# A change to a kernel

A Trainium2 kernel in raw Bass. Each change is traced through the code before it is run; then its result is given, and at the end why.

## The inputs

From the reference program:

~~~python
kernel_name = 'mk_gps_d2_gnn_r8_9a125d'
~~~

The reference program's inputs, by name, type and shape:

~~~text
x: float32 [384, 1024]
src: int32 [6144]
dst: int32 [6144]
edge_type_5: int32 [6144]
L0_gnn_edge_type_weights: float32 [4]
L0_gnn_wq: float32 [1024, 1024]
L0_gnn_bq: float32 [1024]
L0_gnn_wk: float32 [1024, 1024]
L0_gnn_bk: float32 [1024]
L0_gnn_wv: float32 [1024, 1024]
L0_gnn_bv: float32 [1024]
L0_gnn_wiq: float32 [1024, 1024]
L0_gnn_biq: float32 [1024]
L0_gnn_wik: float32 [1024, 1024]
L0_gnn_bik: float32 [1024]
L0_gnn_wiv: float32 [1024, 1024]
L0_gnn_biv: float32 [1024]
L0_gnn_wo: float32 [1024, 1024]
L0_gnn_bo: float32 [1024]
L0_mix_Wq: float32 [1024, 512]
L0_mix_Wk: float32 [1024, 512]
L0_mix_Wv: float32 [1024, 512]
L0_mix_Wo: float32 [512, 1024]
L0_mix_bo: float32 [1024]
L0_ffn_w1: float32 [512, 1024]
L0_ffn_b1: float32 [512]
L0_ffn_w2: float32 [1024, 512]
L0_ffn_b2: float32 [1024]
L1_gnn_W1: float32 [1024, 512]
L1_gnn_b1: float32 [512]
L1_gnn_Wg: float32 [4, 1024, 1]
L1_gnn_bg: float32 [4, 1]
L1_mix_Wq: float32 [1024, 1024]
L1_mix_bq: float32 [1024]
L1_mix_Wk: float32 [1024, 1024]
L1_mix_bk: float32 [1024]
L1_mix_Wv: float32 [1024, 1024]
L1_mix_bv: float32 [1024]
L1_mix_Wp: float32 [1024, 1024]
L1_mix_bp: float32 [1024]
L1_ffn_gate_W: float32 [1024, 8]
L1_ffn_W1: float32 [8, 1024, 256]
L1_ffn_b1: float32 [8, 256]
L1_ffn_W2: float32 [8, 256, 1024]
L1_ffn_b2: float32 [8, 1024]
~~~

## The kernel

This version passes the check below. Parts that the changes do not touch are left out, as marked.

~~~python
import concourse.bass as bass
from concourse import mybir
import math
from contextlib import ExitStack
F32 = mybir.dt.float32
F32R = mybir.dt.float32r
BF16 = mybir.dt.bfloat16
F16 = mybir.dt.float16
I32 = mybir.dt.int32
U32 = mybir.dt.uint32
ALU = mybir.AluOpType
ACT = mybir.ActivationFunctionType
X = mybir.AxisListType.X
P = 128
N = 384
NT = N // P
D = 1024
KD = D // P
H0, DH = 16, 64
HID = 512
KH = HID // P
E = 6144
EC = E // P
NTYPE = 4
HOPS = 4
EXPERTS, EHID = 8, 256
HALF = 512
EPS = 1e-5
CLIP = 1e-5
ROUND = 12582912.0
NO_EDGE = -1.0e30
LATER = 4096.0
GROUPS = EC // 4
LATE, BEHIND = 5, 9
RAW, RING, AHEAD = 3, 4, 3
TILED = RING
ROWS = {}
_at = 0
for _n, _l in (("biv", D), ("bo", D), ("mix_bo", D), ("ffn_b1", HID), ("ffn_b2", D), ("gnn_b1", HID),
               ("wg0", D), ("bk", D), ("wg1", D), ("bv", D), ("wg2", D), ("bq", D), ("wg3", D), ("bp", D)):
    ROWS[_n] = (_at, _l)
    _at += _l
ROW_ORDER = list(ROWS)
ROW_SLOTS = 3
def whole(*names):
    return {n: (slot, ((n, 0, ROWS[n][1]),)) for n, slot in names}
LOADS = {**whole(("biv", 0), ("ffn_b1", 1), ("gnn_b1", 2), ("wg0", 0)),
         "bqk0": (1, (("bq", 0, HALF), ("bk", 0, HALF))), **whole(("wg1", 2), ("bv", 0), ("wg2", 1)),
         "bqk1": (2, (("bq", HALF, D), ("bk", HALF, D))), **whole(("wg3", 1))}
COLS = {"v1": 0, "q1": 8, "k1": 16, "q2": 24, "k2": 32, "e1": 40}
def schedule():
    steps, units = [], []
    def unit(name, i):
        steps.append(("unit", len(units), name, i))
        units.append((name, i))
    def run(name, a, b):
        for i in range(a, b):
            unit(name, i)
    steps.append(("transpose", "xn1"))
    first = [("v1", i) for i in range(KD)] + [("mk", i) for i in range(4)] + [("v2", i) for i in range(8)] + [("mv", i) for i in range(4)]
    for n, u in enumerate(first):
        unit(*u)
# ... lines 63 to 73 left out
    steps.append(("mix0_qT", (0, 1)))
    run("q1", 6, 7)
    steps.append(("mix0_qT", (2, 3)))
    run("q1", 7, 8)
    steps.append(("mix0_out", (0, 1)))
    run("k1", 0, 1)
    steps.append(("mix0_out", (2, 3)))
    run("k1", 1, 4)
    steps.append(("ffn_abs", 0))
    run("k1", 4, 5)
    steps.append(("ffn_mean", 0))
    run("k1", 5, 7)
    steps.append(("degree",))
    steps.append(("w_cast", 0))
    run("k1", 7, 8)
    steps.append(("norm",))
    unit("k2", 0)
    unit("q2", 0)
    steps.append(("first_k", "q2", 1))
    steps.append(("scores", 0))
    steps.append(("scores", 1))
    steps.append(("exps", 0))
    steps.append(("normalise", 0))
    unit("k2", 1)
    steps.extend([("probs", 0), ("exps", 1), ("normalise", 1)])
    unit("q2", 1)
    steps.append(("attend", 0))
    unit("q2", 2)
    steps.append(("scores", 2))
    for h in range(1, H0):
        steps.append(("probs", h))
        if h + 1 < H0:
            steps.append(("exps", h + 1))
            steps.append(("normalise", h + 1))
        odd = h % 2 == 1 and h // 2 + 2 < KD
# ... lines 109 to 126 left out
    def tiled(name, c, t, a=0, b=TILED):
        return ("tile", name, c, t, a, b)
# ... lines 129 to 138 left out
                  ("h_factor", 2), ("square", 2), ("xn3_T", 0), ("x_out", 1), ("h_round", 2), ("h_T", 2),
                  ("h_ev", 2), ("xn3_hi", 0), ("ffn_o", 2)])
    run("g1", 0, 4)
    steps.extend([("xn3_lo", 0), tiled("g1", 0, 0, 0, 2), ("x_norm", 1),
                  ("ahead_lo",), ("ahead_lo",), ("x_out", 2), ("xn3_T", 1), tiled("g1", 0, 0, 2, 4), ("xn3_hi", 1),
                  ("xn3_lo", 1), tiled("g1", 0, 1, 0, 2), ("x_norm", 2), ("xn3_T", 2), tiled("g1", 0, 1, 2, 4),
                  ("xn3_hi", 2), ("xn3_lo", 2), ("g1_out", 0), tiled("g1", 0, 2, 0, 2), tiled("g1", 0, 2, 2, 4),
                  ("g1_out", 1), ("ahead",), ("ahead",), ("g1_out", 2)])
    def exps(name, c, *tiles):
        return [("soft_exp", name, c, t) for t in tiles]
    def ends(name, c, *tiles):
        return [("soft_end", name, c, t) for t in tiles]
    after = {1: [("hop_dot", 0)], 3: [("hop_row", 0), ("hop_mul", 0)], 4: [("hop_msg", 0), *exps("q", 0, 0)],
             5: [*exps("q", 0, 1), *ends("q", 0, 0)], 6: [("hop_sum", 0), *exps("q", 0, 2), *ends("q", 0, 1), ("hop_dot", 1)],
             7: ends("q", 0, 2), 8: [("hop_row", 1), *exps("k", 0, 0), ("hop_mul", 1)],
             9: [("hop_msg", 1), *exps("k", 0, 1), *ends("k", 0, 0)],
             10: [("queries", 0), *exps("k", 0, 2), *ends("k", 0, 1)],
             11: [("hop_sum", 1), ("queries", 1), *ends("k", 0, 2)], 12: [("hop_dot", 2)],
             14: [("context", 0), ("hop_row", 2), ("hop_mul", 2)], 15: [("hop_msg", 2), ("y", 0, 0)],
             16: [("y", 0, 2), *exps("q", 1, 0), ("hop_sum", 2)],
             17: [*exps("q", 1, 1), *ends("q", 1, 0), ("transpose_y", 0), ("hop_dot", 3)],
             18: [*exps("q", 1, 2), *ends("q", 1, 1)],
             19: [("transpose_y", 1), *ends("q", 1, 2), ("hop_row", 3), ("hop_mul", 3)], 20: [("hop_msg", 3), *exps("k", 1, 0)],
             21: [("queries", 2), *exps("k", 1, 1), *ends("k", 1, 0)], 22: [*exps("k", 1, 2), *ends("k", 1, 1), ("hop_sum", 3)],
             23: [("queries", 3), *ends("k", 1, 2)]}
    n = 0
    for c in range(2):
        for name in ("q", "k", "v"):
            for i in range(4 * c, 4 * c + 4):
                unit(name, i)
                n += 1
                steps.extend(after.get(n, []))
    run("wp", 0, 1)
    steps.extend([("part", 0, 1, "wp", 4), ("context", 1)])
# ... lines 173 to 205 left out
def evacuation_order(steps):
    steps = list(steps)
    for n in range(len(steps) - 1):
        if steps[n][0] == "scores" and steps[n][1] > 1 and steps[n + 1][0] == "unit":
            steps[n], steps[n + 1] = steps[n + 1], steps[n]
    n = steps.index(("scores", 2))
    steps[n - 1], steps[n] = steps[n], steps[n - 1]
    return steps
STEPS, UNITS = schedule()
EVAC_STEPS = evacuation_order(STEPS)
UNIT_OF = {u: n for n, u in enumerate(UNITS)}
FEATURE_MAJOR = {"v1": "xn1", "mk": "xn1", "q1": "xn1", "k1": "xn1", "q2": "q1", "k2": "k1", "e1": "xn4"}
NODE_MAJOR = {"v2": ("v1", 4), "mv": ("xn1", 4), "mq": ("xn1", 4), "wo": ("o", 6), "g1": ("xn3", 4), "k": ("xn3", 4),
              "v": ("xn3", 4), "q": ("xn3", 4), "wp": ("y", 4), "e2": ("h", 8)}
STAGGERED = (("wp", 1), ("e2", 1))
BY_TILE = (("wo", 1), ("g1", 0))
def by_tile(name, i):
    per = NODE_MAJOR[name][1] if name in NODE_MAJOR else 1
    return (name, i // per) in BY_TILE and i % per >= per - TILED
def held(name, i):
    return by_tile(name, i) and (name, i) != ("wo", 12 - TILED)
IN_PARTS = {("wp", 4): 1, ("wp", 1): 2, ("wp", 5): 2}
def plan_banks():
    uses, fulls, where = [0] * 8, [0] * 8, {}
    def product(name, bank, unit=None):
        uses[bank] += 1
        if unit is None:
            fulls[bank] += 1
            where[name] = (bank, uses[bank], None, fulls[bank])
        else:
            where[name] = (bank, uses[bank], "unit", unit + 1)
    single = group = 0
    for s in STEPS:
        kind = s[0]
        if kind == "unit":
            _, u, name, i = s
            if name in FEATURE_MAJOR:
                if name in ("v1", "mk"):
                    product(f"{name}.{i}", i % 3, u)
                elif name in ("q2", "k2"):
                    product(f"{name}.{i}", {("k2", 0): 1, ("k2", 1): 1, ("q2", 0): 4, ("q2", 2): 1}.get((name, i), 0), u)
                else:
                    product(f"{name}.{i}", i % 6 if name == "e1" else single % 6, u)
                    single += 1
            else:
                per = NODE_MAJOR[name][1]
                if i % per == 0:
                    for t in range(NT):
                        b = {("wo", 0): (0, 6, 1), ("e2", 0): (4, 5, 0), ("e2", 8): (1, 2, 3)}.get((name, i), tuple(range(
                            3 * (group % 2), 3 * (group % 2) + 3)))[t]
                        product(f"{name}.{i // per}.{t}", b, UNIT_OF[(name, i + per - 1)] if t == NT - 1 else None)
                    group += 1
        elif kind == "edges":
            q = s[1] + s[2]
            if q < GROUPS and (s[2] or q == 0):
                product(f"keys.{q}", 7 - q % 2)
        elif kind == "transpose":
            for k in range(KD):
                product(f"{s[1]}.{k}", (0, 6, 1, 2, 3, 4, 5, 7)[k] if s[1] == "xn1" else k)
        elif kind == "transpose_y":
            for k in range(2 * s[1], 2 * s[1] + 2):
                product(f"y.{k}", 6 + k % 2)
        elif kind == "degree":
            product("degree", 7)
        elif kind == "norm":
            product("norm", 7)
        elif kind == "mix0_kT":
            for t in s[1]:
# ... lines 274 to 301 left out
        elif kind == "xn3_T":
            for b in range(2):
                product(f"xn3.{s[1]}.{b}", 6 + b)
        elif kind == "hop_row":
            product(f"ai.{s[1]}", 3 * (group % 2) + 2)
        elif kind == "hop_sum":
# ... lines 308 to 327 left out
WHERE = plan_banks()
SOFTMAXES = (("mq", 0), ("q", 0), ("k", 0), ("q", 1), ("k", 1))
def sub_no(name, c, t):
    return NT * SOFTMAXES.index((name, c)) + t + 1
def gps_kernel(nc, weights, x_in, edges, rows, cols, tiny, w1_in, w2_in, gate_in, eb2_in, out):
    with ExitStack() as ctx:
        def sem(name):
            return ctx.enter_context(nc.semaphore(name))
        base = (nc.sbuf_base + 63) // 64 * 64
        fence = ctx.enter_context(nc.sbuf_tensor("fence", [P, (nc.sbuf_usable_end - nc.sbuf_base) // 4 - 16], F32))
        del fence
        def at(name, shape, dt, kib):
            return nc.alloc_sbuf_tensor_at(name, shape, dt, offset=base + int(kib * 1024))
# ... lines 341 to 347 left out
        mask = at("mask", [P, NT, N], F32, MASK)
        count = at("count", [P, NT, N], F32, CNT)
        def pair(name, chunks, width, kib):
            return at(name, [P, 2, chunks, width], F32R, kib)
        TT = {"xn1": pair("xn1T", KD, N, R0), "v1": pair("v1T", KD, N, R1), "q1": pair("q1T", KD, N, R1),
# ... lines 353 to 355 left out
        xn1 = at("xn1_nat", [P, NT, D], F32, R2 + 10)
        edge_i = at("edge_i", [P, 3, EC], I32, R2)
        edge_f = at("edge_f", [P, 3, EC], F32, R2 + 1)
        key = at("key", [P, EC], F32, R3)
        four0 = at("four0", [P, EC], F32, R2 + 2.25)
        cls = at("cls", [P, EC], F32, R2 + 2.5)
        flat = at("flat", [P, EC], F32, R3 + 0.25)
        spare = at("spare", [P, EC], F32, R3 + 0.5)
        beyond = at("beyond", [P, 4], F32, R3 + 0.75)
        beyond_i = at("beyond_i", [P, 4], I32, R3 + 0.78125)
        same = at("same", [P, 2, 4 * P], F32, R3 + 2)
        later = at("later", [P, 7 * P], F32, R3 + 6)
        chosen = at("chosen", [P, EC], F32, R2 + 8)
        key_part = at("key_part", [P, 2, EC], F16, R3 + 1)
        v2f = at("v2f", [P, NT, D], F32, AT + 18)
        v2 = at("v2", [P, 2, NT, D], F32R, R2)
# ... lines 372 to 460 left out
        total = at("total", [P, EC], F32, SMALL + 4.25)
        def table(name):
            return nc.dram_tensor(name, (N * N + 4 * P, 1), F32, kind="Internal").ap()
        def tiles_of(tab):
            return tab[0:N * N].rearrange("(t p m) o -> p t (m o)", p=P, m=N)
        mask_table, count_table = table("mask_table"), table("count_table")
        bank = [ctx.enter_context(nc.psum_tensor(f"bank{b}", [P, 512], F32)) for b in range(8)]
# ... lines 468 to 485 left out
        scattered, summed = sem("scattered"), sem("summed")
        ln_stats, ln_rstd, nat_ready = sem("ln_stats"), sem("ln_rstd"), sem("nat_ready")
        xn1_ready, xn4_ready = sem("xn1_ready"), sem("xn4_ready")
        counted, dis_ready = sem("counted"), sem("dis_ready")
# ... lines 490 to 507 left out
        aij_ready, msg_f, msg_ready = sem("aij_ready"), sem("msg_f"), sem("msg_ready")
# ... lines 509 to 519 left out
        def f(ap):
            return ap.bitcast(F32)
        def out_of(name):
            return bank[WHERE[name][0]]
        def wait_bank(pe, name):
            b, n, _, _ = WHERE[name]
            if n > 1:
                pe.wait_ge(bank_emptied[b], n - 1)
        def wait_full(eng, name):
            b, _, by, n = WHERE[name]
            eng.wait_ge(unit_done if by else bank_full[b], n)
        def full(ins, name):
            ins.then_inc(bank_full[WHERE[name][0]], 1)
        def wait_emptied(eng, name):
            b, n, _, _ = WHERE[name]
            eng.wait_ge(bank_emptied[b], n)
        def emptied(ins, name):
            ins.then_inc(bank_emptied[WHERE[name][0]], 1)
        def wait_unit(eng, name, i):
            eng.wait_ge(unit_done, UNIT_OF[(name, i)] + 1)
        def wait_split(eng, u):
            eng.wait_ge(unit_split, u + 1)
        def row_slot(name):
            slot, landed = LOADS[name][0], 0
            for n, (at_, parts) in LOADS.items():
                landed += 16 * len(parts) * (at_ == slot)
                if n == name:
                    return slot, landed
        def wait_row(eng, name):
            slot, n = row_slot(name)
            eng.wait_ge(row_landed[slot], n)
        def row(name, a=0, b=None):
            return row_sb[:, row_slot(name)[0], a:sum(q - p for _, p, q in LOADS[name][1]) if b is None else b]
        def bcast(ap, shape):
            return ap.unsqueeze(len(shape) - 1).to_broadcast(shape)
        def soft_tile(name, c, t):
            if name == "mq":
                return mqn[:, t]
            return qf[:, t, c * HALF:(c + 1) * HALF] if name == "q" else kf[:, t]
        def heads(ap):
            return ap.rearrange("p (h d) -> p h d", d=DH)
# ... lines 561 to 565 left out
            def load_row(name, free=None):
                if free:
                    free()
                slot, at_ = LOADS[name][0], 0
                for n, a, b in LOADS[name][1]:
                    o = ROWS[n][0]
                    sp.dma_start(row_sb[:, slot, at_:at_ + b - a],
                                 rows[o + a:o + b].partition_broadcast(P)).then_inc(row_landed[slot], 16)
                    at_ += b - a
# ... lines 575 to 625 left out
        def _(pool):
            pn = [0]
            def link(ins):
                pn[0] += 1
                ins.then_inc(p_chain, 1)
                pool.wait_ge(p_chain, pn[0])
# ... lines 632 to 640 left out
            def power(dst, src, scale, n):
                link(pool.tensor_scalar(dst, src, scale, EPS, ALU.mult, ALU.add))
                return pool.tensor_tensor(dst, dst, minus_half[:, 0:n], ALU.pow)
            def norm_power():
                for t in range(NT):
                    pool.wait_ge(ln_stats, NT * lns[0] + t + 1)
                    ins = pool.tensor_tensor(rstd[:, t:t + 1], var[:, t:t + 1], minus_half[:, 0:1], ALU.pow)
                    if lns[0] in (0, 2) and t < NT - 1:
                        link(ins)
                        ins = pool.tensor_scalar(shift[:, 1, t:t + 1], mv[:, t, 0:1], rstd[:, t:t + 1], -1.0, ALU.mult, ALU.mult)
                    ins.then_inc(ln_rstd, 1)
                lns[0] += 1
            def add_row(name, t, dst):
                o, n = ROWS[name]
                return pool.dma_start(dst[:, t], rows[o:o + n].partition_broadcast(P), accum_op=ALU.add)
            def scatter(tab, n, src, **how):
                return pool.indirect_dma_start(tab[:, :], bass.IndirectOffsetOnAxis(ap=place[:, n:n + 1].bitcast(U32), axis=0),
                                               src, None, **how)
            lns = [0]
            norm_power()
            link(pool.memset(mask[:], 8 * NO_EDGE))
            pool.dma_start(tiles_of(mask_table), mask[:]).then_inc(mask_clear, 16)
            link(pool.memset(later[:], LATER))
            pool.affine_select(out=later[:], in_=later[:], compare_op=ALU.is_gt, fill=1.0, base=-3 * P,
                               pattern=[[1, 7 * P]], channel_multiplier=-1).then_inc(consts, 1)
            link(pool.iota(beyond_i[:], pattern=[[P, 4]], base=N * N, channel_multiplier=1))
            pool.tensor_copy(beyond[:], beyond_i[:]).then_inc(consts, 1)
            for t in range(NT):
                ins = pool.iota(place[:, EC + t:EC + t + 1], pattern=[[1, 1]], base=t * P * (N + 1), channel_multiplier=N + 1)
                if t:
                    ins.then_inc(consts, 1)
            link(pool.memset(count[:], 0.0))
            pool.dma_start(tiles_of(count_table), count[:]).then_inc(count_clear, 16)
            for s in STEPS:
                if s == ("edges", 0, 0):
                    pool.wait_ge(consts, 7)
                    pool.wait_ge(count_clear, 16)
                    for q in range(GROUPS):
                        pool.wait_ge(placed, q + 1)
                        if q:
                            pool.wait_ge(summed, 16 * 4 * q)
                        for c in range(4 * q, 4 * q + 4):
                            scatter(count_table, c, total[:, c:c + 1], compute_op=ALU.add).then_inc(summed, 16)
                        if q == 0:
                            pool.wait_ge(mask_clear, 16)
                            pool.wait_ge(w8_ready, 1)
                            for t in range(NT):
                                scatter(mask_table, EC + t, w8[:, 2, NTYPE - 1:NTYPE]).then_inc(scattered, 16)
                            pool.wait_ge(valued, 1)
                        pool.wait_ge(scattered, 16 * (NT + 4 * q))
                        for c in range(4 * q, 4 * q + 4):
                            scatter(mask_table, c, value[:, c:c + 1]).then_inc(scattered, 16)
                    pool.wait_ge(summed, 16 * EC)
                    pool.dma_start(count[:], tiles_of(count_table)).then_inc(counted, 16)
                    pool.wait_ge(scattered, 16 * (NT + EC))
                    pool.dma_start(mask[:], tiles_of(mask_table)).then_inc(mask_ready, 16)
                if s[:2] == ("transpose", "xn4"):
                    lns[0] += 1
                    norm_power()
                if s[0] == "in_stats":
                    t = s[1]
                    pool.wait_ge(in_var, t + 1)
                    link(pool.tensor_scalar(power_in[:, t:t + 1], mv[:, t, 1:2], 1.0 + EPS, EPS * EPS, ALU.mult, ALU.add))
                    pool.tensor_tensor(q_s[:, 1, t:t + 1], power_in[:, t:t + 1], minus_half[:, 0:1], ALU.pow).then_inc(in_power, 1)
                    pool.wait_ge(b2_landed, 16 * NT)
                    pool.dma_start(base2[:, t], base1[:, t], accum_op=ALU.add).then_inc(base2_ready[t], 16)
# ... lines 707 to 712 left out
                    pool.wait_ge(ln_stats, NT + t + 1)
                    link(pool.tensor_tensor(rstd[:, t:t + 1], var[:, t:t + 1], minus_half[:, 0:1], ALU.pow))
                    pool.tensor_scalar(shift[:, 1, t:t + 1], mv[:, t, 0:1], rstd[:, t:t + 1], -1.0, ALU.mult,
                                       ALU.mult).then_inc(ln_rstd, 1)
                if s[0] == "unit" and s[2] == "k2":
                    for r in range(2):
                        if r:
                            wait_emptied(pool, f"k2.{s[3]}")
                        else:
                            pool.wait_ge(k_half, s[3] + 1)
                        own, other = slice(64 * r, 64 * r + 64), slice(64 - 64 * r, 128 - 64 * r)
                        pool.dma_start(f(kcat[other, r]), f(kcat[own, r])).then_inc(k_twice, 16)
                if s[0] == "degree":
                    wait_emptied(pool, "degree")
                    pool.tensor_tensor(dis[:, 1], dis[:, 0], minus_half[:, 0:NT], ALU.pow).then_inc(dis_ready, 1)
                if s[0] == "attend" and s[1] == H0 - 1:
                    pool.wait_ge(x_landed, 16)
                    for t in range(NT):
                        add_row("bo", t, base1).then_inc(bo_added, 16)
                    pool.wait_ge(bo_added, 16 * NT)
                    for t in range(NT):
                        add_row("mix_bo", t, base1).then_inc(base1_ready, 16)
                if s == ("g1_out", NT - 1):
                    for t in range(NT):
                        wait_emptied(pool, f"g1.0.{t}")
# ... lines 738 to 760 left out
        def _(act):
            hi, split = [0], [0]
            def hi_part(dst, src, name=None, bias=0.0):
                if name:
                    wait_full(act, name)
                act.activation(dst, src, ACT.Identity, bias=bias).then_inc(act_hi, 1)
                hi[0] += 1
                if name:
                    hi_at[name] = hi[0]
            def split_unit(u):
                act.wait_ge(raw_landed[u % RAW], 16 * (u // RAW + 1))
                if u >= RING:
                    act.wait_ge(unit_done, u - RING + 1)
                act.activation(w_hi[:, u % RING], raw[:, u % RAW], ACT.Copy).then_inc(hi_split, 1)
            def split_up_to(u):
                for n in range(split[0], min(u + 1, len(UNITS))):
                    split_unit(n)
                    split[0] = n + 1
            def chunk_hi(tname, k, name, col=None):
                b = 0.0 if col is None else bias[:, col:col + 1]
                hi_part(TT[tname][:, 0, k], out_of(name)[:, 0:N], name, b)
            def expert(i):
                wait_full(act, f"e1.{i}")
                if i >= 2:
                    act.wait_ge(h_scaled, 2 * (i - 2) + 2)
                emptied(act.activation(hf[:, i % 2], out_of(f"e1.{i}")[:, 0:N], ACT.Relu,
                                       bias=bias[:, COLS["e1"] + i:COLS["e1"] + i + 1]), f"e1.{i}")
                act.wait_ge(h_scaled, 2 * i + 1)
                hi_part(TT["h_a" if i < KD else "h_b"][:, 0, i % KD], hf[:, i % 2])
            def soft_exp(name, c, t):
                n, nh = sub_no(name, c, t), HALF // DH
                dst = soft_tile(name, c, t)
                src = out_of(f"{name}.{c}.{t}")[:] if name == "mq" else dst
                act.wait_ge(q_max, n)
                if n > NT:
                    act.wait_ge(q_ready, n - NT)
                for j in range(nh):
                    hs = slice(j * DH, (j + 1) * DH)
                    act.activation(dst[:, hs], src[:, hs], ACT.Exp, bias=h8[:, t, j:j + 1],
                                   accum_out=k8[:, t, j:j + 1]).then_inc(q_exp, 1)
# ... lines 801 to 805 left out
            for s in EVAC_STEPS:
# ... lines 807 to 830 left out
                if kind == "unit":
# ... lines 832 to 841 left out
                    if name in ("q2", "k2"):
# ... lines 843 to 845 left out
                        for r in range(2):
                            hs = slice(64 * r, 64 * r + 64)
                            dst = qcat[hs, i % 2, r] if name == "q2" else kcat[hs, r, 0]
                            hi_part(dst, out_of(f"{name}.{i}")[hs, 0:N], f"{name}.{i}",
                                    bias[hs, COLS[name] + i:COLS[name] + i + 1])
                    if name == "mk":
                        act.wait_ge(mk_max, i + 1)
                        emptied(act.activation(ekT[:, i], out_of(f"mk.{i}")[:, 0:N], ACT.Exp, bias=mk_s[:, 0, i:i + 1],
                                               accum_out=mk_s[:, 1, i:i + 1]), f"mk.{i}")
                    if name in NODE_MAJOR and i % NODE_MAJOR[name][1] == NODE_MAJOR[name][1] - 1:
                        c = i // NODE_MAJOR[name][1]
# ... lines 857 to 885 left out
                if kind == "mix0_kT":
                    act.wait_ge(placed, GROUPS)
                    for t in s[1]:
                        hi_part(mkn[:, 0, t], out_of(f"kn.{t}")[:], f"kn.{t}")
# ... lines 890 to 1034 left out
        def _(dve):
            vn, hi, split, late = [0], [0], [0], []
            def link(ins):
                vn[0] += 1
                ins.then_inc(v_chain, 1)
                dve.wait_ge(v_chain, vn[0])
            def note(ins):
                vn[0] += 1
                ins.then_inc(v_chain, 1)
            def noted():
                dve.wait_ge(v_chain, vn[0])
            def lo_part(dst, src, hi_ap, name=None, col=None):
                hi[0] += 1
                dve.wait_ge(act_hi, hi[0])
                if col is None:
                    ins = dve.tensor_tensor(dst, src, f(hi_ap), ALU.subtract)
                else:
                    ins = dve.scalar_tensor_tensor(dst, src, bias[:, col:col + 1], f(hi_ap), ALU.add, ALU.subtract)
                if name:
                    emptied(ins, name)
                return ins
            def split_unit(u):
                dve.wait_ge(hi_split, u + 1)
                dve.tensor_tensor(w_lo[:, u % RING], raw[:, u % RAW], f(w_hi[:, u % RING]),
                                  ALU.subtract).then_inc(unit_split, 1)
            def split_up_to(u):
                for n in range(split[0], min(u + 1, len(UNITS))):
                    split_unit(n)
                    split[0] = n + 1
            def chunk_lo(tname, k, name, col=None):
                t = TT[tname]
                lo_part(t[:, 1, k], out_of(name)[:, 0:N], t[:, 0, k], name, col)
            lns = [0]
            def half_stats(src, t, c):
                note(dve.bn_stats(stats[:, t, c], src[:, t, c * HALF:(c + 1) * HALF]))
            def tile_stats(t):
                noted()
                note(dve.bn_aggr(mv[:, t], stats[:, t]))
                noted()
                dve.tensor_scalar(var[:, t:t + 1], mv[:, t, 1:2], EPS, None, ALU.add).then_inc(ln_stats, 1)
                lns[0] += 1
            def layer_norm(src, dst, t):
                n = (lns[0] - 1) // NT * NT + t + 1
                dve.wait_ge(ln_rstd, n)
                dve.wait_ge(ln_stats, n)
                dve.tensor_scalar(dst[:, t], src[:, t], mv[:, t, 0:1], rstd[:, t:t + 1], ALU.subtract,
                                  ALU.mult).then_inc(nat_ready, NT)
# ... lines 1082 to 1109 left out
            def quant_rows(q, t, least):
                one = slice(t, t + 1)
                link(dve.tensor_scalar(q[:, 3, one], q[:, 2, one], least, 1.0 / 127.0, ALU.max, ALU.mult))
                link(dve.reciprocal(q[:, 5, one], q[:, 3, one]))
            def quant_back(q, w, t):
                one = slice(t, t + 1)
                note(dve.scalar_tensor_tensor(q[:, 6, one], q[:, 3, one], w_s[:, 1, w:w + 1], q[:, 1, one], ALU.mult, ALU.mult))
            def wo_out(c, t):
                pr = f"wo.{c}.{t}"
                sl = slice(c * HALF, (c + 1) * HALF)
                dve.wait_ge(base1_ready, 16 * NT)
                wait_full(dve, pr)
                emptied(dve.tensor_tensor_reduce(out=base1[:, t, sl], in0=out_of(pr)[:], in1=base1[:, t, sl],
                                                 scale=1.0, scalar=-3.0e38, op0=ALU.add, op1=ALU.max,
                                                 accum_out=span[:, 0, c, t:t + 1]), pr)
                wait_emptied(dve, pr)
                half_stats(base1, t, c)
            def wo_min(c, t):
                note(dve.tensor_reduce(span[:, 1, c, t:t + 1], base1[:, t, c * HALF:(c + 1) * HALF], X, ALU.min))
            def expert_split(i):
                e = i // 2
                tile = TT["h_a"] if i < KD else TT["h_b"]
                wait_emptied(dve, f"e1.{i}")
                if i % 2 == 0:
                    wait_full(dve, f"cw.{e}")
                dve.tensor_tensor(hf[:, i % 2], hf[:, i % 2], out_of(f"cw.{e}")[:, 0:N], ALU.mult).then_inc(h_scaled, 1)
                dve.wait_ge(h_scaled, 2 * i + 1)
                hi[0] += 1
                dve.wait_ge(act_hi, hi[0])
                dve.tensor_tensor(tile[:, 1, i % KD], hf[:, i % 2], f(tile[:, 0, i % KD]), ALU.subtract).then_inc(h_scaled, 1)
            def dead_edges(q, first=0, end=4):
                pr = f"keys.{q}"
                wait_full(dve, pr)
                for j in range(first, end):
                    c = 4 * q + j
                    ins = dve.scalar_tensor_tensor(same[:, c % 2], out_of(pr)[:], key[:, c:c + 1],
                                                   later[:, (3 - j) * P:(7 - j) * P], ALU.is_equal, ALU.mult,
                                                   accum_out=total[:, c:c + 1])
                    if j == 3:
                        emptied(ins, pr)
# ... lines 1150 to 1152 left out
            def edge_group(q):
                noted()
                sl = slice(4 * q, 4 * q + 4)
                link(dve.scalar_tensor_tensor(spare[:, sl], total[:, sl], LATER, beyond[:], ALU.is_ge, ALU.mult))
                dve.tensor_tensor(place[:, sl], spare[:, sl], flat[:, sl], ALU.max).then_inc(placed, 1)
            dve.wait_ge(edges_landed, 16)
# ... lines 1159 to 1162 left out
            link(dve.tensor_scalar(four0[:], edge_f[:, 2], 0.0, 4.0, ALU.is_equal, ALU.mult))
            note(dve.scalar_tensor_tensor(flat[:], edge_f[:, 0], float(N), edge_f[:, 1], ALU.mult, ALU.add))
            note(dve.scalar_tensor_tensor(cls[:], edge_f[:, 2], -1.0, four0[:], ALU.add, ALU.add))
            for t in range(NT):
                dve.wait_ge(x_tile[t], 16)
# ... lines 1168 to 1172 left out
            for s in EVAC_STEPS:
# ... lines 1174 to 1206 left out
                if kind == "transpose_y":
                    for k in range(2 * s[1], 2 * s[1] + 2):
                        chunk_lo("y", k, f"y.{k}")
                if kind == "degree":
                    wait_full(dve, "degree")
                    emptied(dve.tensor_scalar(dis[:, 0], out_of("degree")[:, 0:2 * NT:2], 1.0, None, ALU.max), "degree")
                if kind == "norm":
                    wait_full(dve, "norm")
                    for t in range(NT):
                        ins = dve.scalar_tensor_tensor(count[:, t], count[:, t], dis[:, 1, t:t + 1], out_of("norm")[:, 0:N],
                                                       ALU.mult, ALU.mult)
                        if t == NT - 1:
                            emptied(ins, "norm")
                if kind == "unit":
                    _, u, name, i = s
                    if u + AHEAD < len(UNITS) and not held(name, i) and (name, i) != ("k2", 1):
                        if name in NODE_MAJOR and (name, (i + 1) / NODE_MAJOR[name][1] - 1) in STAGGERED:
                            late.append(u + AHEAD)
                        else:
                            split_up_to(u + AHEAD)
                    if name in ("v1", "q1", "k1"):
                        chunk_lo(name, i, f"{name}.{i}", COLS[name] + i)
                    if name in ("q2", "k2"):
                        for r in range(2):
                            hi[0] += 1
                            dve.wait_ge(act_hi, hi[0])
# ... lines 1233 to 1243 left out
                    if (name, i) == ("q", 0):
                        wait_emptied(dve, f"ffn_o.{NT - 1}.1")
                        dve.memset(f(ctx1[:]), 0.0).then_inc(ctx_f, 1)
                        dve.tensor_copy(v_hi[:, :, :, P:P + 2].rearrange("p t j c -> p (t j) c"),
                                        ones[:, 0:2 * NT * KH].rearrange("p (j c) -> p j c", c=2)).then_inc(v_ones, 1)
                    if name == "mk":
                        wait_full(dve, f"mk.{i}")
                        dve.tensor_reduce(mk_s[:, 0, i:i + 1], out_of(f"mk.{i}")[:, 0:N], X, ALU.max,
                                          negate=True).then_inc(mk_max, 1)
                    if name in NODE_MAJOR and i % NODE_MAJOR[name][1] == NODE_MAJOR[name][1] - 1:
# ... lines 1254 to 1303 left out
                if kind == "mix0_context":
                    wait_emptied(dve, "mk.3")
                    link(dve.reciprocal(mk_s[:, 2], mk_s[:, 1]))
                    wait_full(dve, "mix_context")
# ... lines 1308 to 1376 left out
                if kind == "in_stats":
                    t = s[1]
                    wo_out(1, t)
                    noted()
                    dve.bn_aggr(mv[:, t], stats[:, t]).then_inc(in_var, 1)
                if kind == "in_amax":
# ... lines 1383 to 1385 left out
                    dve.wait_ge(in_var, t + 1)
                    noted()
                    note(dve.scalar_tensor_tensor(q_s[:, 2, one], span[:, 0, 0, one], span[:, 0, 1, one], mean, ALU.max, ALU.subtract))
                    link(dve.scalar_tensor_tensor(q_s[:, 4, one], span[:, 1, 0, one], span[:, 1, 1, one], mean, ALU.min, ALU.subtract))
                    link(dve.scalar_tensor_tensor(q_s[:, 2, one], q_s[:, 4, one], -1.0, q_s[:, 2, one], ALU.mult, ALU.max))
# ... lines 1391 to 1401 left out
                if kind == "hn":
                    t = s[1]
                    pr = f"ffn_h.{t}"
                    wait_row(dve, "ffn_b1")
                    noted()
                    wait_full(dve, pr)
                    emptied(dve.scalar_tensor_tensor(hn[:, t], out_of(pr)[:], q_s[:, 6, t:t + 1], row("ffn_b1"),
                                                     ALU.mult, ALU.add), pr)
                if kind == "h_max":
                    t = s[1]
                    dve.wait_ge(h_gelu, t + 1)
                    note(dve.tensor_reduce(h_s[:, 2, t:t + 1], hn[:, t], X, ALU.max, apply_absolute_value=True))
                if kind == "h_factor":
                    t = s[1]
                    noted()
                    link(dve.tensor_scalar(h_s[:, 3, t:t + 1], h_s[:, 2, t:t + 1], CLIP * math.sqrt(EPS), 1.0 / 127.0, ALU.max, ALU.mult))
                    dve.reciprocal(h_s[:, 5, t:t + 1], h_s[:, 3, t:t + 1]).then_inc(h_factored, 1)
                if kind == "x_out":
# ... lines 1420 to 1422 left out
                    dve.wait_ge(base2_ready[t], 16)
                    noted()
                    for c in range(2):
                        pr = f"ffn_o.{t}.{c}"
# ... lines 1427 to 1440 left out
                if kind == "g1_out":
# ... lines 1442 to 1446 left out
                    lo_part(g2[:, 1, t], g[:, t], g2[:, 0, t]).then_inc(g_ready, 1)
                if kind == "hop_dot":
                    n = s[1]
                    for t in range(NT):
                        wait_emptied(dve, f"hop.{n - 1}.{t}" if n else f"g1.0.{t}")
                    wait_row(dve, f"wg{n}")
                    for t in range(NT):
                        for j in range(2):
                            dve.wait_ge(v_chain, vn[0] - (t + j > 0))
                            note(dve.tensor_tensor_reduce(out=gjunk[:, j], in0=g[:, t], in1=row(f"wg{n}", j * HID, (j + 1) * HID),
                                                          scale=1.0, scalar=0.0, op0=ALU.mult, op1=ALU.add,
                                                          accum_out=aij[:, j, t:t + 1]))
                    noted()
                    dve.tensor_scalar(aij[:, 1], aij[:, 1], tiny_sb[:, 4 + n:5 + n], None, ALU.add).then_inc(aij_ready, 1)
                if kind == "hop_mul":
                    wait_emptied(dve, f"ai.{s[1]}")
                    dve.tensor_tensor(msg[:], msg[:], count[:], ALU.mult).then_inc(msg_f, 1)
                if kind == "hop_msg":
                    n = s[1]
                    dve.wait_ge(msg_f, n + 1)
                    lo_part(msg2[:, 1], msg[:], msg2[:, 0]).then_inc(msg_ready, 1)
                if kind == "hop_sum":
                    n = s[1]
                    for t in range(NT):
                        pr = f"hop.{n}.{t}"
                        if n == 0:
                            dve.wait_ge(x1_added, 16 * NT)
                        wait_full(dve, pr)
# ... lines 1475 to 1479 left out
                if kind == "context":
                    dve.wait_ge(ctx_f, 1)
                    for b in range(2):
# ... lines 1483 to 1487 left out
                        for r in range(2):
                            hs = slice(64 * r, 64 * r + 64)
                            note(dve.tensor_tensor(ctx1[hs, 1, js, hs], src[hs, :, hs], f(ctx1[hs, 0, js, hs]), ALU.subtract))
                            ins = dve.tensor_tensor(ctx1[hs, 1, js, P + r], src[hs, :, P], f(ctx1[hs, 0, js, P + r]),
                                                    ALU.subtract)
                            if r == 1:
                                emptied(ins, pr)
                            else:
                                note(ins)
                if kind == "queries":
                    for j in range(2 * s[1], 2 * s[1] + 2):
# ... lines 1499 to 1561 left out
        def _(pe):
            HI, LO = 0, 1
            PASSES = ((HI, HI), (HI, LO), (LO, HI))
            HIGH_FIRST = {("v1", 0): (((HI, HI),), ((LO, HI),), ((HI, LO),)), ("v1", 1): (((HI, HI),), ((HI, LO),), ((LO, HI),)),
                          ("e1", 0): (((HI, HI), (LO, HI)), ((HI, LO),))}
            def products(dst, terms):
                last = None
                for n, (a, b) in enumerate(terms):
                    for m, (pa, pb) in enumerate(PASSES):
                        last = pe.matmul(dst, a(pa), b(pb), start=(n == 0 and m == 0),
                                         stop=(n == len(terms) - 1 and m == 2))
                return last
            def transposes(name, srcs):
                wait_bank(pe, name)
                for n, src in enumerate(srcs):
                    last = pe.transpose(out_of(name)[:, n * P:(n + 1) * P], src, ident[:])
                full(last, name)
            def spread(name, col):
                wait_bank(pe, name)
                for t in range(NT):
                    last = pe.matmul(out_of(name)[:, t * P:(t + 1) * P], col(t).to_broadcast([P, P]), ident[:],
                                     start=True, stop=True)
                full(last, name)
# ... lines 1585 to 1587 left out
            def keys(q):
                pr = f"keys.{q}"
                wait_bank(pe, pr)
                for j in range(4):
                    c = 4 * q + j
                    for h in range(2):
                        last = pe.matmul(out_of(pr)[:, j * P:(j + 1) * P], key_part[:, h, c:c + 1].to_broadcast([P, P]),
                                         ident_h[:], start=(h == 0), stop=(h == 1))
                full(last, pr)
            for s in STEPS:
                kind = s[0]
                if kind == "edges":
                    q = s[1] + s[2]
                    if q < GROUPS and (s[2] or q == 0):
                        keys(q)
                if kind == "transpose":
# ... lines 1604 to 1615 left out
                if kind == "transpose_y":
                    pe.wait_ge(y_ready, (NT + 1) * (s[1] // 2 + 1))
                    for k in range(2 * s[1], 2 * s[1] + 2):
                        transposes(f"y.{k}", [qf[:, t, k * P:(k + 1) * P] for t in range(NT)])
                if kind == "degree":
                    pe.wait_ge(counted, 16)
                    wait_bank(pe, "degree")
                    for c in range(NT):
                        for r in range(NT):
                            last = pe.matmul(out_of("degree")[:, 2 * c:2 * c + 2], count[:, r, c * P:(c + 1) * P], ones[:, 0:2],
                                             start=(r == 0), stop=(r == NT - 1))
                    full(last, "degree")
# ... lines 1628 to 1729 left out
                if kind == "mix0_kT":
                    wait_emptied(pe, "mk.3")
                    for t in s[1]:
                        transposes(f"kn.{t}", [ekT[:, j, t * P:(t + 1) * P] for j in range(KH)])
# ... lines 1734 to 1951 left out
def kernel(**inputs):
# ... lines 1953 to 1956 left out
    def feature_major(w):
        k, m = w.shape
        return w.reshape(k // P, P, m // P, P).transpose(2, 1, 0, 3).reshape(-1, P, D)
    def node_major(w):
        k, m = w.shape
        return w.reshape(k // (2 * P), 2, P, m // HALF, HALF).transpose(3, 0, 2, 1, 4).reshape(m // HALF, k // (2 * P), P, D)
# ... lines 1963 to 1991 left out
    args = [nc.dram_tensor(n, v.shape, mybir.dt.from_np(v.dtype), kind="ExternalInput").ap() for n, v in arrays.items()]
    args.append(nc.dram_tensor("out", (N, D), F32, kind="ExternalOutput").ap())
# ... lines 1994 to 1996 left out
~~~

## The check

Each version is built for the chip and then run in the instruction-level simulator with its race detector on. The run must end, and the outputs must be finite and agree with the reference within bounds. A version can fail by a data race, a semaphore race, a deadlock, NaN or inf, wrong values, a read of memory that it has not written, or a refusal by the build. The simulator fills memory that was never written with NaN and refuses most reads of bytes that still belong to an earlier tile.

## Change 1, to the kernel above

~~~diff
--- before.py
+++ after.py
@@ -31,6 +31,7 @@
 NO_EDGE = -1.0e30
 LATER = 4096.0
 GROUPS = EC // 4
+BEHIND_K2 = 3
 LATE, BEHIND = 5, 9
 RAW, RING, AHEAD = 3, 4, 3
 TILED = RING
@@ -83,10 +84,8 @@
     run("k1", 4, 5)
     steps.append(("ffn_mean", 0))
     run("k1", 5, 7)
-    steps.append(("degree",))
     steps.append(("w_cast", 0))
     run("k1", 7, 8)
-    steps.append(("norm",))
     unit("k2", 0)
     unit("q2", 0)
     steps.append(("first_k", "q2", 1))
@@ -148,7 +147,7 @@
         return [("soft_exp", name, c, t) for t in tiles]
     def ends(name, c, *tiles):
         return [("soft_end", name, c, t) for t in tiles]
-    after = {1: [("hop_dot", 0)], 3: [("hop_row", 0), ("hop_mul", 0)], 4: [("hop_msg", 0), *exps("q", 0, 0)],
+    after = {1: [("degree",), ("hop_dot", 0)], 2: [("norm",)], 3: [("hop_row", 0), ("hop_mul", 0)], 4: [("hop_msg", 0), *exps("q", 0, 0)],
              5: [*exps("q", 0, 1), *ends("q", 0, 0)], 6: [("hop_sum", 0), *exps("q", 0, 2), *ends("q", 0, 1), ("hop_dot", 1)],
              7: ends("q", 0, 2), 8: [("hop_row", 1), *exps("k", 0, 0), ("hop_mul", 1)],
              9: [("hop_msg", 1), *exps("k", 0, 1), *ends("k", 0, 0)],
@@ -241,7 +240,7 @@
             _, u, name, i = s
             if name in FEATURE_MAJOR:
                 if name in ("v1", "mk"):
-                    product(f"{name}.{i}", i % 3, u)
+                    product(f"{name}.{i}", i % 3 + 3 * (name == "mk"), u)
                 elif name in ("q2", "k2"):
                     product(f"{name}.{i}", {("k2", 0): 1, ("k2", 1): 1, ("q2", 0): 4, ("q2", 2): 1}.get((name, i), 0), u)
                 else:
@@ -656,6 +655,11 @@
             def scatter(tab, n, src, **how):
                 return pool.indirect_dma_start(tab[:, :], bass.IndirectOffsetOnAxis(ap=place[:, n:n + 1].bitcast(U32), axis=0),
                                                src, None, **how)
+            def add_counts(q):
+                if q:
+                    pool.wait_ge(summed, 16 * 4 * q)
+                for c in range(4 * q, 4 * q + 4):
+                    scatter(count_table, c, total[:, c:c + 1], compute_op=ALU.add).then_inc(summed, 16)
             lns = [0]
             norm_power()
             link(pool.memset(mask[:], 8 * NO_EDGE))
@@ -677,10 +681,8 @@
                     pool.wait_ge(count_clear, 16)
                     for q in range(GROUPS):
                         pool.wait_ge(placed, q + 1)
-                        if q:
-                            pool.wait_ge(summed, 16 * 4 * q)
-                        for c in range(4 * q, 4 * q + 4):
-                            scatter(count_table, c, total[:, c:c + 1], compute_op=ALU.add).then_inc(summed, 16)
+                        if q < GROUPS - BEHIND_K2:
+                            add_counts(q)
                         if q == 0:
                             pool.wait_ge(mask_clear, 16)
                             pool.wait_ge(w8_ready, 1)
@@ -690,8 +692,6 @@
                         pool.wait_ge(scattered, 16 * (NT + 4 * q))
                         for c in range(4 * q, 4 * q + 4):
                             scatter(mask_table, c, value[:, c:c + 1]).then_inc(scattered, 16)
-                    pool.wait_ge(summed, 16 * EC)
-                    pool.dma_start(count[:], tiles_of(count_table)).then_inc(counted, 16)
                     pool.wait_ge(scattered, 16 * (NT + EC))
                     pool.dma_start(mask[:], tiles_of(mask_table)).then_inc(mask_ready, 16)
                 if s[:2] == ("transpose", "xn4"):
@@ -722,6 +722,11 @@
                             pool.wait_ge(k_half, s[3] + 1)
                         own, other = slice(64 * r, 64 * r + 64), slice(64 - 64 * r, 128 - 64 * r)
                         pool.dma_start(f(kcat[other, r]), f(kcat[own, r])).then_inc(k_twice, 16)
+                    if 0 < s[3] <= BEHIND_K2:
+                        add_counts(GROUPS - BEHIND_K2 - 1 + s[3])
+                    if s[3] == BEHIND_K2 + 1:
+                        pool.wait_ge(summed, 16 * EC)
+                        pool.dma_start(count[:], tiles_of(count_table)).then_inc(counted, 16)
                 if s[0] == "degree":
                     wait_emptied(pool, "degree")
                     pool.tensor_tensor(dis[:, 1], dis[:, 0], minus_half[:, 0:NT], ALU.pow).then_inc(dis_ready, 1)
~~~

### Trace

1. The hunks in order.
 - `BEHIND_K2 = 3` is a new constant.
 - Steps `("degree",)` and `("norm",)` leave the k1 run.
 - They return in `after`: `degree` before `hop_dot 0` after trip 1, and `norm` after trip 2. Both touch bank 7, `count`, `dis`.
 - `mk` moves from banks 0..2 to banks 3..5.
 - `add_counts(q)` is a new Pool helper: `count_table`, `total`, `place`, `summed`.
 - The edge loop calls it only for `q < GROUPS - BEHIND_K2`.
 - The wait on `summed` and the load of `count` leave the edge loop.
 - They return in the Pool's `k2` steps: groups in units 1..3, the load in unit 4.

2. The split of the scatter groups. GROUPS = 48 // 4 = 12, so the edge loop adds q = 0..8. At k2 unit 1 the call is `add_counts(12 - 3 - 1 + 1)` = 9, unit 2 gives 10, unit 3 gives 11. Every group runs once. Group 0 has no wait, group 4 waits `summed` ≥ 256, and group 11 waits 704. Each of these is the full count of all previous scatters, so no later increment can stand in for it. Unit 4 waits 16 * 48 = 768, the full total, and then loads `count`. The accumulating DMAs of different groups cannot overlap on a repeated address, which the Trainium skill warns of. Within one scatter the duplicates are redirected by `beyond` as before.

3. Are `total` and `place` still intact when read late? `placed` ≥ 12 was waited in the edge loop, so both are written. `total` is at `SMALL + 4.25`; the maps of the neighbours and of `place` are left out, so no overlap can be shown. The printed temporaries that get reused (`key`, `same`, `later`) are not operands of the scatter.

4. Can the Pool stall? k2 unit 1 first waits `k_half` and the emptied count of `k2.1`, then issues the scatters. Nothing printed that feeds k2 depends on `counted`. The only printed consumer of `counted` is the PE's `pe.wait_ge(counted, 16)` in `degree`, now after q unit 0, far behind k2 unit 4. The Pool reaches its own `degree` step after `g1_out`, in the same order as the PE. No cycle appears.

5. mk in banks 3, 4, 5, 3. `plan_banks` walks STEPS in the order in which the PE walks them, so every `WHERE` count is recomputed. xn1 put chunks 4, 5, 6 in banks 3, 4, 5 (tuple `(0,6,1,2,3,4,5,7)`), so mk.0 has n = 2 and `wait_bank` waits for one emptying. mk.3 is the third use of bank 3 and waits for two. ACT empties mk units in order, so `wait_emptied(dve, "mk.3")` still implies that the earlier sums were issued and finished on that in-order queue. v2 goes to banks 0..2 and mv to 3..5, each through its own counts. This closes on `pe.wait_ge(bank_emptied[b], n - 1)`.

6. Degree and norm in their new place, bank 7. xn3's second half used bank 7 earlier, and `wait_bank` orders the degree matmuls after its emptying. DVE takes `degree` with `wait_full`, the Pool raises the power after `wait_emptied(pool, "degree")`, and `dis_ready` follows. The PE's norm is `spread`-like, its step partly left out, and DVE waits `wait_full(dve, "norm")`. DVE's writes to `count` come after the PE's degree reads, since PE matmuls complete in program order and the norm product's increment is later. `ones` is still live, because q unit 0 copies it.

7. Who reads `count` after norm? `hop_mul` does: `dve.tensor_tensor(msg[:], msg[:], count[:], ALU.mult)`. It is on DVE, and norm's `dve.scalar_tensor_tensor(count[:, t], count[:, t], ...)` is on DVE as well. The question is whether issue order suffices. The Trainium skill says that the DRAIN does not make a same-engine read-after-write safe and that a semaphore is needed for it; one intervening op removed the stale read in its measurement, which is an observation and not an ordering. The kernel keeps the same discipline: `context` opens with `dve.wait_ge(ctx_f, 1)` for a DVE memset made many instructions earlier, `wo_out` waits on its own `emptied` before `half_stats`, and `hop_dot` waits `v_chain` even two instructions back.

8. What does norm signal? t = 0 and t = 1 increment nothing. t = 2 does `emptied(ins, "norm")`, that is `bank_emptied[7]`. It gives no `v_chain` increment, and none follows before `hop_mul 0`, so a `noted()` there would not cover it.

9. DVE's sequence now: unit q0, `degree`, `hop_dot 0`, unit q1 (split of q1 + 3), `norm`, unit q2 (split of q2 + 3), `hop_mul 0`. Between norm and `hop_mul` DVE waits `hi_split` for that split and then `wait_emptied(dve, "ai.0")`. The DVE branches printed from `hop_dot` straight to `hop_mul` hold no `hop_row` work.

10. Does `ai.0` being empty imply that norm finished? `product(f"ai.{s[1]}", 3 * (group % 2) + 2)` is bank 2 or 5, never 7, so its bank count says nothing of norm. Its input comes from `aij`, signalled by `aij_ready` in `hop_dot 0`, which DVE issues before norm. The PE reaches `hop_row 0` after unit q2, needing at most q2's split, which DVE made three units earlier and so before norm. ACT's split of q2 + 3 waits `unit_done` and `raw_landed`. The code that refills `raw` is left out, but slot reuse needs only the split of q2, three units earlier, again before norm.

11. Does a later user of bank 7 carry the order across? The PE would have to wait on `bank_emptied[7]` for a product between norm and `hop_row 0`. Between them lie unit q2 and `hop_row 0` alone. The next bank 7 product in the printed part is `transpose_y` (`6 + k % 2`), at trip 17. In the earlier place, norm sat before the whole attention block and the `xn3` transposes, and xn3's bank 7 use alone made the PE wait for norm's emptying long before `hop_mul`. The move removes that chain.

12. Hops 1 to 3 read `count` too: trips 8, 14, 19. The first, at trip 3, is the earliest. In all printed lines no wait orders it after norm's three writes.

13. Weighing. The scatter split, the `count` load, mk's banks and bank 7 hold by their counts. The unordered pair is norm's write of `count` against `hop_mul 0`'s read on the same engine, with only an unrelated split between them. It lies in the program on every schedule, so a race detector should report it, whatever the values turn out to be. The remaining doubt is in left-out ACT and SP lines that might carry an order. The forecast is a data race on `count`.

Verdict before the run: it fails with a data race (chance of passing: 17 in 100).

### Result

The version failed with a data race.

~~~text
RaceCondition: Single-core race (core 0)
READ(count_55) without proper synchronization with prior op WRITE(count_55) which is DVE instruction #658, but this READ is only synchronized with DVE instructions through #656.
Prior Instruction I-3595 : DVE TensorScalarPtr wait:S[bank_full7]>=40 out=[dt.float32@count_55_set:[[1152, 128], [1, 384]]] in=[dt.float32@count_55_set:[[1152, 128], [1, 384]], dt.float32@dis_157_set+3:[[6, 128], [1, 1]], dt.float32@bank7_set:[[512, 128], [1, 384]]] op0=AluOpType.mult reverse0=False op1=AluOpType.mult reverse1=False apply_transpose=False is_tensor_scalar_addr=False is_scalar_tensor_tensor=True is_tensor_tensor_scan=False negate_second_output=False 
Current Instruction I-3601 : DVE TensorTensor wait:S[bank_emptied2]>=30 out=[dt.float32@msg_112_set:[[1152, 128], [1, 1152]]] in=[dt.float32@msg_112_set:[[1152, 128], [1, 1152]], dt.float32@count_55_set:[[1152, 128], [1, 1152]]] op=AluOpType.mult  update:S[msg_f]++1
~~~

## Trying a fix

Steps 7 to 11 found it: write #658 is norm's t = 0 (`dis+3`, `count` offset 0), and `hop_mul` 0's `bank_emptied2` wait leaves DVE synchronized only through #656. The repair waits for norm's last, already signalled write, bank 7's emptying, before hop 0 reads `count`; later hops inherit it.

~~~diff
--- before.py
+++ after.py
@@ -1465,4 +1465,6 @@
                     dve.tensor_scalar(aij[:, 1], aij[:, 1], tiny_sb[:, 4 + n:5 + n], None, ALU.add).then_inc(aij_ready, 1)
                 if kind == "hop_mul":
+                    if s[1] == 0:
+                        wait_emptied(dve, "norm")
                     wait_emptied(dve, f"ai.{s[1]}")
                     dve.tensor_tensor(msg[:], msg[:], count[:], ALU.mult).then_inc(msg_f, 1)
~~~

The t = 2 write increments `bank_emptied[7]` and follows the other two on DVE's in-order queue, so the wait covers all three. It was issued earlier, so no cycle arises. The next printed bank 7 increments, from `transpose_y`, come after this wait. No new increment or space is used. The remaining risk is a second fault later in the program, perhaps in left-out lines, that this message hid. Chance of passing: 88 in 100.

The patched version passed the check.

The pass confirms, in the simulator's check, that waiting for the t = 2 increment orders all three `count` writes; the patched version was not run on a chip. The patch cures the fault and adds no order beyond what the read needs. It gives up only DVE's freedom to start `hop_mul` 0 before its own `norm` writes finish. No part of the change is undone.

## Why change 1 failed

The rule, stated by the message, is that a DVE read must be synchronised with the DVE write before it; issue order alone does not count. In the passing kernel `norm` stood before `k2`, and later PE uses of bank 7, such as `xn3`, wait for `bank_emptied[7]` long before `hop_mul`. The move took that order away.

On a chip it is unclear: the DVE page says DRAIN does not make this read safe, yet one intervening op removed staleness in its measurement, and a weight split lies between here. Not run on a chip.

The trace in hindsight. The forecast was right. Steps 7 to 11 decided it, step 10 above all.

Step 5 is false in "v2 goes to banks 0..2 and mv to 3..5": v2 has 8 units at 4 per group, so v2.0 takes 0..2, v2.1 takes 3..5 and mv.0 takes 0..2 again.

Step 10 is unsupported in "which DVE made three units earlier": the unit three before q2 is g1.3, which `held` excludes from splitting in the printed `unit` branch, and the `ahead` branches are left out. q0 splits through q3 at the latest, still before `norm`, so the conclusion stands.

Step 3 rested on a left-out memory map; the patched version shows no fault there in the simulator. Step 6's reason for `ones` being live does not follow, since `degree` comes after q unit 0's copy; the patched version shows no fault there either. The doubt in step 13 about left-out ACT and SP lines is settled: the message finds no order.

To carry over. When a step that rewrites an SBUF buffer in place is moved next to its reader on the same DVE queue, check that the reader's waits reach, directly or through another engine's waits, an increment made by the last write or by a later compute instruction on that queue, or that an explicit drain stands between the two. The old distance may have supplied that order, here through a later use of the same PSUM bank.
